# A change to a kernel

A Trainium2 kernel in raw Bass. Each change is traced through the code before it is run; then its result is given, and at the end why.

## The inputs

From the reference program:

~~~python
kernel_name = 'mk_gnn_preln_d2_gnn_r8_6b074a'
~~~

The reference program's inputs, by name, type and shape:

~~~text
x: float32 [1250, 512]
src: int32 [21250]
dst: int32 [21250]
edge_attr_128: float32 [21250, 128]
L0_gnn_Wl0: float32 [512, 512]
L0_gnn_bl0: float32 [512]
L0_gnn_Wr0: float32 [512, 512]
L0_gnn_Wl1: float32 [512, 512]
L0_gnn_bl1: float32 [512]
L0_gnn_Wr1: float32 [512, 512]
L1_gnn_W1: float32 [512, 640]
L1_gnn_b1: float32 [512]
L1_gnn_W2: float32 [512, 512]
L1_gnn_b2: float32 [512]
L1_gnn_W_ih: float32 [1536, 512]
L1_gnn_W_hh: float32 [1536, 512]
L1_gnn_b_ih: float32 [1536]
L1_gnn_b_hh: float32 [1536]
L1_gnn_gamma: float32 [512]
L1_gnn_beta: float32 [512]
L1_gnn_run_mean: float32 [512]
L1_gnn_run_var: float32 [512]
~~~

## The kernel

This version passes the check below. Parts that the changes do not touch are left out, as marked.

~~~python
import concourse.bass as bass
from concourse import mybir
from contextlib import ExitStack
P = 128
N = 1250
D = 512
ED = 128
E = 21250
NT = -(-N // P)
NP = NT * P
LAST = N - (NT - 1) * P
KC = D // P
ET = -(-E // P)
FULL = E // P
TAIL = E - FULL * P
U = 3
TC = 172
ROWS2 = ET - P
EPS = 1e-5
NG = 14
GT = 12
GP = GT // 2
NPAIR = (ET - 1) // 2
PAIRS_OF = [min(GP, NPAIR - g * GP) for g in range(NG)]
BASE_MAX = NP - P
NW = 10
GB = 5
EB = 4
MB = 3
JOBS = []
# ... lines 31 to 56 left out
JOB = {name: i for i, name in enumerate(JOBS)}
LN_CHUNKS = [(0, NT), (0, NT - 2), (NT - 2, NT)]
STAGED = ["Wl0", "Wr0", "Wl1", "Wr1", "W1a", "W2", "ih_r", "hh_r", "ih_n", "hh_n", "ih_z", "hh_z"]
LAST_JOB = {w: JOB[(w, KC - 1)] for w in STAGED}
LAST_JOB["W1a"] = JOB[("W1b", 0)]
SLOT = {"Wl0": "A", "Wr0": "B", "Wl1": "A", "Wr1": "B", "W1a": "A", "W1b": "E", "W2": "B", "ih_r": "A",
        "hh_r": "C", "ih_n": "B", "hh_n": "A", "ih_z": "C", "hh_z": "B"}
def build_gnn(nc, x, src, dst, edge_attr, Wl0, bl0, Wr0, Wl1, bl1, Wr1, W1, b1, W2, b2, W_ih, W_hh,
              b_ih, b_hh, gamma, beta, run_mean, run_var, out, p_table, h_stash, xh_stash):
    f32, f32r, f16, i32 = mybir.dt.float32, mybir.dt.float32r, mybir.dt.float16, mybir.dt.int32
    ALU, ACT, AX = mybir.AluOpType, mybir.ActivationFunctionType, mybir.AxisListType
# ... lines 68 to 71 left out
    with ExitStack() as ctx:
        KB = 1024
        top = [nc.sbuf_base + (-nc.sbuf_base) % 32]
        def region(nbytes):
            at = top[0]
            top[0] += nbytes
            assert top[0] <= nc.sbuf_usable_end, (top[0], nc.sbuf_usable_end)
            return at
        class Part:
            def __init__(self, start, nbytes):
                self.at, self.end = start, start + nbytes
            def __call__(self, name, shape, dt):
                size = mybir.dt.size(dt)
                for s in shape[1:]:
                    size *= s
                size += (-size) % 32
                t = nc.alloc_sbuf_tensor_at(name, shape, dt, offset=self.at)
                self.at += size
                assert self.at <= self.end, (name, self.at - self.end)
                return t
        def part(nbytes):
            return Part(region(nbytes), nbytes)
        misc = part(13 * KB + KB // 4)
        ident = misc("ident", [P, P], f32)
        iota = misc("iota", [P, P], f32)
# ... lines 97 to 115 left out
        base_b = misc("base_b", [P, NG], f32)
        dstR = misc("dstR", [P, NG * GT], f32)
        dstX = misc("dstX", [P, ET], f32)
        window = misc("window", [P, NW], f32)
        tab2 = misc("tab2", [1, 32], i32)
        sums = misc("sums", [P, 3, NT], f32)
        feat = part(40 * KB)
        feat_at = feat.at
# ... lines 124 to 134 left out
        AT = sage("AT", [P, NT, NP], f32)
# ... lines 136 to 156 left out
        gline = rows("gline", [P, 4], f32)
        gkey = rows("gkey", [P, NG * GT], f32)
        last_base = rows("last_base", [P, 1], f32)
# ... lines 160 to 166 left out
        line_i = rows("line_i", [1, 2, 32], i32)
        def inside(at, nbytes):
            return Part(big + int(at * KB), int(nbytes * KB))
        before = inside(0, 20)
        h2 = before("h2", [P, NT, D], f32)
        in_m = inside(0, 24)
        m = [in_m(f"m{j}", [P, 2 * D], f32) for j in range(MB)]
        Racc = inside(24, 22)("Racc", [P, KC, NP], f32)
        edge = inside(46, 24)
        ea = [edge(f"ea{j}", [P, 2, ED], f32) for j in range(EB)]
        eaT_hi = [edge(f"eaT_hi{j}", [P, 2 * P], f32r) for j in range(MB)]
        eaT_lo = [edge(f"eaT_lo{j}", [P, 2 * P], f32r) for j in range(MB)]
        hot = [edge(f"hot{j}", [P, 2 * P], f32) for j in range(MB)]
        Rtmp = [edge(f"Rtmp{j}", [P, D], f32) for j in range(2)]
        ones_f = edge("ones_f", [P, P], f32)
        diag = [edge(f"diag{j}", [P, P], f32) for j in range(2)]
        zeros = edge("zeros", [P, D], f16)
        RT_lo = inside(0, 20)("RT_lo", [P, KC, NP], f32r)
        RT_hi = inside(46, 20)("RT_hi", [P, KC, NP], f32r)
        in_ta = inside(20, 4)
# ... lines 187 to 194 left out
        u_lo = Part(x_at, 20 * KB)("u_lo", [P, NT, D], f32r)
        rn = Part(x_at, 20 * KB)("rn", [P, NT, D], f32)
        in_xs = Part(x_at, 20 * KB)
        gathered = [in_xs(f"gathered{j}", [P, 2 * D], f32) for j in range(GB)]
        tmps = part(12 * KB)
        tmp_at = tmps.at
        va = [tmps(f"va{j}", [P, D], f32) for j in range(2)]
# ... lines 202 to 219 left out
        ps = ctx.enter_context(nc.psum_tensor("ps", [P, 8 * D], f32))
        bank = [ps[:, b * D:(b + 1) * D] for b in range(8)]
# ... lines 222 to 224 left out
        names = """idx_zero idx_loaded x_loaded const ends_made tables ends_bcast tile_tables
            reach_made reach_T tab_ready tab2_ready hot_ready hot_used counts_done counts_out ln_stats ln_sqrt ln_ready
            h_made staged tr_pe tr_hi tr_lo u_done u_out sv_done z_made g_made x1_made
            h2_made p_done p_made xh_made h_stored xh_stored bias_loaded bias_sqrt
            u_lo u_whole sums_made
            ea_T ea_hi ea_lo q_done q_used m_made hot_made summed racc_zero
            R_out R_T R_added RT_hi RT_lo diag_made cntb_done cntb_out agg_done agg_f agg_hi agg_lo
            x_ea x_idx x_gathered x_T x_hi x_lo x_q x_add x_m x_hot x_summed x_R_out x_R_T x_R_added
            r_done r_sum r_made n_done n_hn n_mul n_bias n_sum n_made z_done z_sum z_gate z_diff z_mul
            z_base z_out dve_chain pool_chain gate gate_bias n_bias_loaded""".split()
        S = {n: ctx.enter_context(nc.semaphore("s_" + n)) for n in names}
        x_again = [ctx.enter_context(nc.semaphore(f"s_x_again{j}")) for j in range(2)]
        p_stored = [ctx.enter_context(nc.semaphore(f"s_p_stored{j}")) for j in range(2)]
        ea_loaded = [ctx.enter_context(nc.semaphore(f"s_ea_loaded{j}")) for j in range(EB)]
        p_gathered = [ctx.enter_context(nc.semaphore(f"s_p_gathered{j}")) for j in range(GB)]
        h_loaded = [ctx.enter_context(nc.semaphore(f"s_h_loaded{j}")) for j in range(2)]
        xh_loaded = [ctx.enter_context(nc.semaphore(f"s_xh_loaded{j}")) for j in range(2)]
        out_stored = [ctx.enter_context(nc.semaphore(f"s_out_stored{j}")) for j in range(2)]
        block = ctx.enter_context(nc.Block())
        class Visits:
            def __init__(self, eng):
                self.eng, self.base, self.at = eng, [], []
            def load(self, c):
                if not self.at:
                    self.at.append(self.eng.value_load(tab[0:1, 16:17], min_val=1, max_val=700))
                while len(self.base) <= c:
                    k = len(self.base)
                    self.base.append(self.eng.value_load(tab[0:1, k:k + 1], min_val=-U * 700, max_val=ET))
                    self.at.append(self.eng.value_load(tab[0:1, 17 + k:18 + k], min_val=2, max_val=700))
            def of(self, c):
                self.load(c)
                return self.base[c], self.at[c], self.at[c + 1]
        def first_tile(eng, v, base):
            return nc.s_assert_within(eng.snap(v * U + base), 0, TC - U,
                                      skip_runtime_bounds_check_because="the tile tables bound the visits")
        class Rest:
            def __init__(self, eng):
                self.eng = eng
                eng.wait_ge(S["tab2_ready"], 1)
                self.windows = eng.value_load(tab2[0:1, 0:1], min_val=1, max_val=NW)
                self.tiles = eng.value_load(tab2[0:1, 1:2], min_val=1, max_val=ET)
            def tile(self, i):
                return nc.s_assert_within(self.eng.snap(i * -1 + (ET - 1)), 0, ET - 1,
                                          skip_runtime_bounds_check_because="the loop counts the tiles")
        XE, XM, XG, XT = NPAIR % EB, NPAIR % MB, NPAIR % GB, NPAIR % 2
        XQ = psQ[XT][:, 0:D]
        XR = psQ[XT][:, D:2 * D]
        @block.sync
        def _(sp):
# ... lines 274 to 284 left out
            def stage_weights(w):
                if STAGED.index(w):
                    sp.wait_ge(S["tr_pe"], LAST_JOB[STAGED[STAGED.index(w) - 1]] + 1)
                rows_of = weight_rows[w]
                sp.dma_start(stage[:, :, 0:rows_of.shape[1]], rows_of.rearrange("(b p) k -> p b k", p=P))\
                  .then_inc(S["staged"], 16)
# ... lines 291 to 318 left out
            with sp.Fori(0, rest.windows) as w:
                with sp.Fori(0, rest.tiles) as i:
                    t = rest.tile(i)
# ... lines 322 to 349 left out
        def _(pool):
            chain = [0]
            def link(ins):
                chain[0] += 1
                ins.then_inc(S["pool_chain"], 1)
                pool.wait_ge(S["pool_chain"], chain[0])
# ... lines 356 to 381 left out
                pool.wait_ge(S["h2_made"], n + 1)
                pool.wait_ge(S["x1_made"], n + 1)
                pool.tensor_tensor(xt[:, n, :], x1[:, n, :], h2[:, n, :], ALU.add).then_inc(S["xh_made"], 1)
            pool.memset(zeros[:, :], 0.0)
            pool.memset(Racc[:, :, :], 0.0).then_inc(S["racc_zero"], 1)
            pool.wait_ge(S["xh_stored"], 16 * NT)
            pool.wait_ge(p_stored[0], 16 * (NT // 2))
            pool.wait_ge(p_stored[1], 16 * (NT // 2))
            for n in range(NPAIR):
                b = n % GB
                if n >= GB:
                    pool.wait_ge(S["m_made"], n - GB + 1)
                for j in range(2):
                    pool.indirect_dma_start(
# ... lines 396 to 398 left out
            rest = Rest(pool)
            pool.wait_ge(S["m_made"], NPAIR - GB + 1)
            with pool.Fori(0, rest.windows) as w:
                with pool.Fori(0, rest.tiles) as i:
                    v = w * ET + i
                    pool.wait_ge(S["x_summed"], v + 1)
                    pool.sem_inc(S["gate"], 1)
                    t = rest.tile(i)
                    pool.tensor_copy(idx[:, :], srcI[:, bass.ds(t, 1)]).then_inc(S["x_idx"], 1)
# ... lines 408 to 429 left out
        def _(act):
# ... lines 431 to 435 left out
            def ln_root(k):
                act.wait_ge(S["ln_stats"], k + 1)
                a, b = LN_CHUNKS[k]
                act.activation(ln[:, 1, a:b], ln[:, 0, a:b], ACT.Sqrt).then_inc(S["ln_sqrt"], 1)
            def hi_part(name, k):
                j = JOB[(name, k)]
                act.wait_ge(S["tr_pe"], j + 1)
                if name in ("h", "g", "h2"):
                    o = hT_hi[:, k, :]
                elif name == "W1b":
                    o = W1b_hi[:, :]
                else:
                    o = slot[SLOT[name]][0][:, k, :]
                i = psT[j % 2][:, :]
                act.activation(o, i, ACT.Copy).then_inc(S["tr_hi"], 1)
# ... lines 451 to 464 left out
            def make_h(c):
                if c < 2:
                    act.wait_ge(S["ln_ready"], 1)
                else:
                    act.wait_ge(S["tr_pe"], JOB[("h", c - 2)] + 1)
                act.activation(ht[c % 2][:, :], xt[:, c, :], ACT.Relu, bias=shift[:, c:c + 1],
                               scale=rstd[:, c:c + 1]).then_inc(S["h_made"], 1)
# ... lines 472 to 493 left out
            def u_out(layer, n):
                act.wait_ge(S["u_done"], layer * NT + n + 1)
                act.activation(u_hi[:, n, :], bank[n % 2], ACT.Copy).then_inc(S["u_out"], 1)
# ... lines 497 to 516 left out
            def reload_x(n):
                act.dma_start(ht[n % 2][0:P if n < NT - 1 else LAST, :], x[n * P:min((n + 1) * P, N), :])\
                   .then_inc(x_again[n % 2], 16)
# ... lines 520 to 532 left out
            def make_h2(n):
                act.activation(h2[:, n, :], x1[:, n, :], ACT.Relu, bias=shift[:, n:n + 1],
                               scale=rstd[:, n:n + 1]).then_inc(S["h2_made"], 1)
            def store_p(n):
                act.wait_ge(S["p_made"], n + 1)
                act.dma_start(p_table[n * P:(n + 1) * P, :], va[n % 2][:, :]).then_inc(p_stored[n % 2], 16)
            act.wait_ge(S["tab2_ready"], 1)
            def hi_of_edges(n):
                act.wait_ge(S["ea_T"], n + 1)
                if n >= MB:
                    act.wait_ge(S["q_done"], n - MB + 1)
                act.activation(eaT_hi[n % MB][:, :], psT[n % 2][:, 0:2 * P], ACT.Copy).then_inc(S["ea_hi"], 1)
            def relu_messages(n):
                act.wait_ge(S["q_used"], n + 1)
                if n >= MB:
                    act.wait_ge(S["summed"], n - MB + 1)
                act.activation(m[n % MB][:, :], gathered[n % GB][:, :], ACT.Relu).then_inc(S["m_made"], 1)
            def take_window(g):
                act.wait_ge(S["summed"], min(GP * (g + 1), NPAIR))
                if g >= 2:
                    act.wait_ge(S["R_T"], g - 1)
                act.activation(Rtmp[g % 2][:, :], bank[4], ACT.Copy).then_inc(S["R_out"], 1)
            make_h2(0)
            make_h2(1)
            for n in range(NT):
# ... lines 558 to 577 left out
            hi_of_edges(2)
            act.wait_ge(S["h_stored"], 16 * NT)
            for n in range(NPAIR):
                if n >= GP + 2 and (n - 2) % GP == 0:
                    take_window((n - 2) // GP - 1)
                if n + 3 < NPAIR:
                    hi_of_edges(n + 3)
                relu_messages(n)
            rest = Rest(act)
            act.wait_ge(S["q_done"], NPAIR - MB + 1)
            act.wait_ge(S["summed"], NPAIR - MB + 1)
            act.wait_ge(S["R_T"], NG - 1)
            with act.Fori(0, rest.windows) as w:
                with act.Fori(0, rest.tiles) as i:
                    v = w * ET + i
                    act.wait_ge(S["x_T"], v + 2)
                    act.activation(eaT_hi[XM][:, 0:P], psT[XT][:, 0:P], ACT.Copy).then_inc(S["x_hi"], 1)
                    act.wait_ge(S["x_add"], v + 1)
                    act.activation(m[XM][:, 0:D], gathered[XG][:, 0:D], ACT.Relu).then_inc(S["x_m"], 1)
                    act.wait_ge(S["x_summed"], v + 2)
                    act.activation(Rtmp[XT - 1][:, :], XR, ACT.Copy).then_inc(S["x_R_out"], 1)
            take_window(NG - 1)
            act.wait_ge(S["R_added"], NG)
            for i in range(6):
                nb, half = i // 2, i % 2
                w = min(D, NP - nb * D)
                act.activation(RT_hi[:, 2 * half:2 * half + 2, nb * D:nb * D + w],
                               Racc[:, 2 * half:2 * half + 2, nb * D:nb * D + w], ACT.Copy).then_inc(S["RT_hi"], 1)
            for i in range(3 * KC):
                nb, oc = i // KC, i % KC
                act.wait_ge(S["agg_f"], i + 1)
                act.wait_ge(S["agg_done"], KC * (nb + 1))
                w = min(D, NP - nb * D)
                act.activation(RT_hi[:, oc, nb * D:nb * D + w], ta[i % 2][:, 0:w], ACT.Copy).then_inc(S["agg_hi"], 1)
                if i == 3:
                    act.wait_ge(S["RT_lo"], 6)
                    for k in range(KC):
                        hi_part("hh_r", k)
# ... lines 616 to 637 left out
        def _(dve):
            chain = [0]
            def link(ins):
                chain[0] += 1
                ins.then_inc(S["dve_chain"], 1)
                dve.wait_ge(S["dve_chain"], chain[0])
# ... lines 644 to 693 left out
            dve.scalar_tensor_tensor(tab[0:1, 0:NT], line[0:1, 4, 15:15 + NT], -float(U), line[0:1, 0, 0:NT],
                                     ALU.mult, ALU.add).then_inc(S["tab_ready"], 1)
            link(dve.tensor_scalar(base_b[:, :], gends[:, 0, :], float(BASE_MAX), None, ALU.min))
            link(dve.tensor_tensor(gends[:, 2, :], gends[:, 1, :], base_b[:, :], ALU.subtract))
            link(dve.tensor_reduce(gline[:, 0:1], gends[:, 2, :], AX.X, ALU.max))
            link(dve.tensor_scalar(gline[:, 1:2], gline[:, 0:1], float(P - 1), None, ALU.is_le))
            dve.tensor_scalar(tab2[0:1, 0:1], gline[0:1, 1:2], float(1 - NW), float(NW), ALU.mult, ALU.add)
            dve.tensor_scalar(tab2[0:1, 1:2], gline[0:1, 1:2], float(1 - ET), float(ET), ALU.mult, ALU.add)
            dve.tensor_copy(tab2[0:1, 2:2 + NG], base_b[0:1, :])
            link(dve.tensor_tensor(last_base[:, :], base_b[:, NG - 1:NG], gline[:, 1:2], ALU.mult))
            dve.wait_ge(S["const"], 2)
            dve.tensor_copy(tab2[0:1, 16:16 + NW], window[0:1, :])
            link(dve.tensor_tensor(gkey[:, :].rearrange("p (g t) -> p g t", t=GT),
                                   dstF[:, 0:NG * GT].rearrange("p (g t) -> p g t", t=GT),
                                   base_b[:, :].unsqueeze(2).to_broadcast([P, NG, GT]), ALU.subtract))
            dve.tensor_copy(tab2[0:1, 16:17], last_base[0:1, :])
            dve.tensor_scalar(dstX[:, :], dstF[:, 0:ET], last_base[:, 0:1], None, ALU.subtract)
            link(dve.tensor_scalar(dstR[:, :], gkey[:, :], 1.0, gline[:, 1:2], ALU.add, ALU.mult))
            dve.tensor_scalar(dstR[:, :], dstR[:, :], 1.0, None, ALU.subtract).then_inc(S["tab2_ready"], 1)
            def ln_begin(k):
                a, b = LN_CHUNKS[k]
                dve.tensor_scalar(ln[:, 0, a:b], mv[:, a:b, 1], EPS, None, ALU.add).then_inc(S["ln_stats"], 1)
            def ln_finish(k):
                a, b = LN_CHUNKS[k]
                dve.wait_ge(S["ln_sqrt"], k + 1)
                link(dve.reciprocal(ln[:, 2, a:b], ln[:, 1, a:b]))
                link(dve.tensor_tensor(ln[:, 3, a:b], ln[:, 2, a:b], ln[:, 2, a:b], ALU.mult))
                link(dve.tensor_tensor(ln[:, 4, a:b], ln[:, 3, a:b], ln[:, 0, a:b], ALU.mult))
                link(dve.tensor_scalar(ln[:, 5, a:b], ln[:, 4, a:b], -0.5, 1.5, ALU.mult, ALU.add))
                link(dve.tensor_tensor(rstd[:, a:b], ln[:, 5, a:b], ln[:, 2, a:b], ALU.mult))
                dve.scalar_tensor_tensor(shift[:, a:b], mv[:, a:b, 0], -1.0, rstd[:, a:b], ALU.mult, ALU.mult)\
                   .then_inc(S["ln_ready"], 1)
            def lo_part(name, k):
                j = JOB[(name, k)]
                dve.wait_ge(S["tr_hi"], j + 1)
                if name in ("h", "g", "h2"):
                    hi, lo = (t[:, k, :] for t in (hT_hi, hT_lo))
                elif name == "W1b":
                    hi, lo = W1b_hi[:, :], W1b_lo[:, :]
                else:
                    hi, lo = (t[:, k, :] for t in slot[SLOT[name]])
                i = psT[j % 2][:, :]
                dve.tensor_tensor(lo, i, hi.bitcast(f32), ALU.subtract).then_inc(S["tr_lo"], 1)
# ... lines 737 to 765 left out
            def u_whole(layer):
                dve.wait_ge(S["u_lo"], (layer + 1) * NT)
                with dve.If(exact > 0):
                    for n in range(NT):
                        dve.tensor_tensor(u_all[:, n, :], u_hi[:, n, :].bitcast(f32), u_lo[:, n, :].bitcast(f32),
                                          ALU.add)
                dve.drain().then_inc(S["u_whole"], 1)
            def u_lo_of(layer, n):
                dve.wait_ge(S["u_out"], layer * NT + n + 1)
                dve.tensor_tensor(u_lo[:, n, :], bank[n % 2], u_hi[:, n, :].bitcast(f32), ALU.subtract)\
                   .then_inc(S["u_lo"], 1)
# ... lines 777 to 795 left out
            def sage_sum(layer, n):
                dve.wait_ge(S["sv_done"], layer * NT + n + 1)
                if layer == 0 and n >= 2:
                    dve.wait_ge(S["g_made"], n - 1)
                link(dve.tensor_tensor(va[n % 2][:, :], bank[4 + n % 2], (bl0_b, bl1_b)[layer][:, :], ALU.add))
                dve.scalar_tensor_tensor(za[n % 2][:, :], bank[2 + n % 2], rcnt[:, n:n + 1], va[n % 2][:, :],
                                         ALU.mult, ALU.add).then_inc(S["z_made"], 1)
# ... lines 803 to 814 left out
            def stats(n):
                dve.wait_ge(S["x1_made"], n + 1)
                link(dve.bn_stats(bn6[:, n, :], x1[:, n, :]))
                return dve.bn_aggr(mv[:, n, :], bn6[:, n, :])
# ... lines 819 to 835 left out
            def lo_of_edges(n):
                dve.wait_ge(S["ea_hi"], n + 1)
                if n >= MB:
                    dve.wait_ge(S["q_done"], n - MB + 1)
                dve.tensor_tensor(eaT_lo[n % MB][:, :], psT[n % 2][:, 0:2 * P], eaT_hi[n % MB][:, :].bitcast(f32),
                                  ALU.subtract).then_inc(S["ea_lo"], 1)
            def add_gathered(n):
                dve.wait_ge(S["q_done"], n + 1)
                dve.wait_ge(p_gathered[n % GB], 32 * (n // GB + 1))
                dve.tensor_tensor(gathered[n % GB][:, :], psQ[n % 2], gathered[n % GB][:, :], ALU.add)\
                   .then_inc(S["q_used"], 1)
            def one_hot(n):
                if n >= MB:
                    dve.wait_ge(S["summed"], n - MB + 1)
                for j in range(2):
                    last = dve.tensor_scalar(hot[n % MB][:, j * P:(j + 1) * P], iota[:, :],
                                             dstR[:, 2 * n + j:2 * n + j + 1], None, ALU.is_equal)
                last.then_inc(S["hot_made"], 1)
            def add_window(g):
                base = dve.value_load(tab2[0:1, 2 + g:3 + g], min_val=0, max_val=BASE_MAX)
                dve.wait_ge(S["R_T"], g + 1)
                if g:
                    dve.wait_ge(S["R_added"], g)
                else:
                    dve.wait_ge(S["racc_zero"], 1)
                o = Racc[:, :, bass.ds(base, P)]
                dve.tensor_tensor(o, bank[5].rearrange("p (k n) -> p k n", k=KC), o, ALU.add).then_inc(S["R_added"], 1)
            def diagonal(c):
                if c >= 2:
                    dve.wait_ge(S["cntb_done"], c - 1)
                dve.tensor_scalar(diag[c % 2][:, :], ident[:, :], cnt[:, c:c + 1], None, ALU.mult)\
                   .then_inc(S["diag_made"], 1)
            def cntb_copy(q):
                w = min(D, NP - q * D)
                dve.wait_ge(S["cntb_done"], min(NT, KC * (q + 1)))
                dve.tensor_copy(cntb[:, q * D:q * D + w], bank[(3, 4, 2)[q]][:, 0:w]).then_inc(S["cntb_out"], 1)
            lo_part("h2", 0)
            lo_part("h2", 1)
            dve.memset(ones_f[:, :], 1.0).then_inc(S["diag_made"], 1)
            diagonal(0)
            link(stats(NT - 1))
# ... lines 877 to 899 left out
            lo_of_edges(0)
            lo_of_edges(1)
            lo_of_edges(2)
            for n in range(NPAIR):
                add_gathered(n)
                one_hot(n)
                if n + 3 < NPAIR:
                    lo_of_edges(n + 3)
                if n >= GP + 2 and (n - 2) % GP == 0:
                    add_window((n - 2) // GP - 1)
            rest = Rest(dve)
            dve.wait_ge(S["q_done"], NPAIR - MB + 1)
            dve.wait_ge(S["R_added"], NG - 1)
            dve.wait_ge(S["summed"], NPAIR - MB + 1)
            with dve.Fori(0, rest.windows) as w:
                at = dve.value_load(tab2[0:1, bass.ds(dve.snap(w + 16), 1)], min_val=0, max_val=BASE_MAX)
                with dve.Fori(0, rest.tiles) as i:
                    v = w * ET + i
                    t = rest.tile(i)
                    dve.tensor_scalar(hot[XM][:, 0:P], iota[:, :], window[:, bass.ds(w, 1)], dstX[:, bass.ds(t, 1)],
                                      ALU.add, ALU.is_equal).then_inc(S["x_hot"], 1)
                    dve.wait_ge(S["x_hi"], v + 1)
                    dve.tensor_tensor(eaT_lo[XM][:, 0:P], psT[XT][:, 0:P], eaT_hi[XM][:, 0:P].bitcast(f32),
                                      ALU.subtract).then_inc(S["x_lo"], 1)
                    dve.wait_ge(S["x_q"], v + 1)
                    dve.wait_ge(S["x_gathered"], v * 16 + 16)
                    dve.tensor_tensor(gathered[XG][:, 0:D], XQ, gathered[XG][:, 0:D], ALU.add).then_inc(S["x_add"], 1)
                    dve.wait_ge(S["x_R_T"], v + 1)
                    o = Racc[:, :, bass.ds(at, P)]
                    dve.tensor_tensor(o, XR.rearrange("p (k n) -> p k n", k=KC), o, ALU.add)\
                       .then_inc(S["x_R_added"], 1)
                    dve.wait_ge(S["x_R_added"], v + 2)
            add_window(NG - 1)
            for i in range(6):
                nb, half = i // 2, i % 2
                w = min(D, NP - nb * D)
                dve.wait_ge(S["RT_hi"], i + 1)
                dve.tensor_tensor(RT_lo[:, 2 * half:2 * half + 2, nb * D:nb * D + w],
                                  Racc[:, 2 * half:2 * half + 2, nb * D:nb * D + w],
                                  RT_hi[:, 2 * half:2 * half + 2, nb * D:nb * D + w].bitcast(f32), ALU.subtract)\
                   .then_inc(S["RT_lo"], 1)
            def agg_lo(i):
                nb, oc = i // KC, i % KC
                w = min(D, NP - nb * D)
                dve.wait_ge(S["agg_hi"], i + 1)
                dve.tensor_tensor(RT_lo[:, oc, nb * D:nb * D + w], ta[i % 2][:, 0:w],
                                  RT_hi[:, oc, nb * D:nb * D + w].bitcast(f32), ALU.subtract)\
                   .then_inc(S["agg_lo"], 1)
# ... lines 948 to 971 left out
            def n_sum(n):
                dve.wait_ge(S["n_bias"], n + 1)
                if n >= 2:
                    dve.wait_ge(S["n_made"], n - 1)
                dve.tensor_tensor(te[n % 2][:, :], bank[2 + n % 2], ta[n % 2][:, :], ALU.add).then_inc(S["n_sum"], 1)
# ... lines 977 to 1012 left out
        def _(pe):
# ... lines 1014 to 1045 left out
            def product(o, lhs, rhs, start=True, stop=True):
                for kc in range(KC):
                    for p, (a, b) in enumerate(((0, 0), (0, 1), (1, 0))):
                        last = pe.matmul(o, lhs[a](kc), rhs[b](kc), start=start and kc == 0 and p == 0,
                                         stop=stop and kc == KC - 1 and p == 2)
                return last
            def nodes(t, n):
                if t is RT:
                    return tuple((lambda kc, y=y: y[:, kc, n * P:(n + 1) * P]) for y in t)
                return tuple((lambda kc, y=y: y[:, n, kc * P:(kc + 1) * P]) for y in t)
            def weights(name):
                return tuple((lambda kc, y=y: y[:, kc, :]) for y in slot[SLOT[name]])
# ... lines 1058 to 1064 left out
            for c in range(NT):
                if c >= 2:
                    pe.wait_ge(S["counts_out"], c - 1)
                A = psA[c % 2]
# ... lines 1069 to 1087 left out
            def product_u(layer, n):
                i = layer * NT + n
                if i >= 2:
                    pe.wait_ge(S["u_lo"], i - 1)
                pe.wait_ge(S["tr_lo"], JOB[(("h", "g")[layer], n)] + 1)
                product(bank[n % 2], nodes(hT, n), weights(f"Wl{layer}")).then_inc(S["u_done"], 1)
# ... lines 1094 to 1142 left out
            def transpose_edges(n):
                b = n % EB
                pe.wait_ge(ea_loaded[b], 16 * (n // EB + 1))
                if n >= 2:
                    pe.wait_ge(S["ea_lo"], n - 1)
                for j in range(2):
                    last = pe.transpose(psT[n % 2][:, j * P:(j + 1) * P], ea[b][:, j, :], ident[:, :])
                last.then_inc(S["ea_T"], 1)
            def multiply_edges(n):
                hi, lo = eaT_hi[n % MB], eaT_lo[n % MB]
                pe.wait_ge(S["ea_lo"], n + 1)
                if n >= 2:
                    pe.wait_ge(S["q_used"], n - 1)
                for j in range(2):
                    o, e = psQ[n % 2][:, j * D:(j + 1) * D], slice(j * P, (j + 1) * P)
                    pe.matmul(o, hi[:, e], W1b_hi[:, :], start=True, stop=False)
                    pe.matmul(o, hi[:, e], W1b_lo[:, :], start=False, stop=False)
                    last = pe.matmul(o, lo[:, e], W1b_hi[:, :], start=False, stop=True)
                last.then_inc(S["q_done"], 1)
            def sum_messages(n):
                g, i = n // GP, n % GP
                pe.wait_ge(S["m_made"], n + 1)
                pe.wait_ge(S["hot_made"], n + 1)
                if i == 0 and g:
                    pe.wait_ge(S["R_out"], g)
                for j in range(2):
                    last = pe.matmul(bank[4], hot[n % MB][:, j * P:(j + 1) * P], m[n % MB][:, j * D:(j + 1) * D],
                                     start=i == 0 and j == 0, stop=i == PAIRS_OF[g] - 1 and j == 1)
                last.then_inc(S["summed"], 1)
            def turn_window(g):
                pe.wait_ge(S["R_out"], g + 1)
                if g:
                    pe.wait_ge(S["R_added"], g)
                for b in range(KC):
                    last = pe.transpose(bank[5][:, b * P:(b + 1) * P], Rtmp[g % 2][:, b * P:(b + 1) * P], ident[:, :])
                last.then_inc(S["R_T"], 1)
            pe.sem_inc(S["x_T"], 1)
            pe.sem_inc(S["x_summed"], 1)
            pe.sem_inc(S["x_R_added"], 1)
            def job_h2(n):
                pe.wait_ge(S["h2_made"], n + 1)
                job("h2", n)
            job_h2(0)
            for n in range(NT):
# ... lines 1187 to 1193 left out
                product(bank[n % 2], nodes(hT, n), weights("W1a")).then_inc(S["p_done"], 1)
                pe.wait_ge(S["diag_made"], n + 2)
                pe.matmul(bank[(3, 4, 2)[n // KC]][:, (n % KC) * P:(n % KC + 1) * P], ones_f[:, :],
                          diag[n % 2][:, :], start=True, stop=True).then_inc(S["cntb_done"], 1)
            for k in range(KC):
                job("ih_r", k)
# ... lines 1200 to 1202 left out
            pe.wait_ge(S["p_made"], NT)
            pe.wait_ge(S["cntb_out"], 3)
            multiply_edges(0)
            transpose_edges(2)
            for n in range(NPAIR):
                if n + 3 < NPAIR:
                    transpose_edges(n + 3)
                if n + 1 < NPAIR:
                    multiply_edges(n + 1)
                if n >= GP + 2 and (n - 2) % GP == 0:
                    turn_window((n - 2) // GP - 1)
                if n >= 2:
                    sum_messages(n - 2)
            rest = Rest(pe)
            pe.wait_ge(S["ea_lo"], NPAIR - 1)
            pe.wait_ge(S["q_used"], NPAIR - 1)
            with pe.Fori(0, rest.windows) as w:
                with pe.Fori(0, rest.tiles) as i:
                    v = w * ET + i
                    pe.wait_ge(S["x_ea"], v * 16 + 16)
                    pe.transpose(psT[XT][:, 0:P], ea[XE][:, 0, :], ident[:, :]).then_inc(S["x_T"], 1)
                    pe.wait_ge(S["x_lo"], v + 1)
                    pe.matmul(XQ, eaT_hi[XM][:, 0:P], W1b_hi[:, :], start=True, stop=False)
                    pe.matmul(XQ, eaT_hi[XM][:, 0:P], W1b_lo[:, :], start=False, stop=False)
                    pe.matmul(XQ, eaT_lo[XM][:, 0:P], W1b_hi[:, :], start=False, stop=True).then_inc(S["x_q"], 1)
                    pe.wait_ge(S["x_m"], v + 1)
                    pe.wait_ge(S["x_hot"], v + 1)
                    pe.wait_ge(S["x_R_added"], v + 1)
                    pe.matmul(XR, hot[XM][:, 0:P], m[XM][:, 0:D], start=True, stop=True).then_inc(S["x_summed"], 1)
                    pe.wait_ge(S["x_R_out"], v + 1)
                    for b in range(KC):
                        last = pe.transpose(XR[:, b * P:(b + 1) * P], Rtmp[XT - 1][:, b * P:(b + 1) * P], ident[:, :])
                    last.then_inc(S["x_R_T"], 1)
            sum_messages(NPAIR - 2)
            sum_messages(NPAIR - 1)
            turn_window(NG - 1)
            w2 = slot[SLOT["W2"]]
            for i in range(3 * KC):
                nb, oc = i // KC, i % KC
                w = min(D, NP - nb * D)
                if oc == 0:
                    pe.wait_ge(S["RT_lo"], 2 * (nb + 1))
                if i >= 6:
                    pe.wait_ge(S["agg_f"], i - 5)
                product(bank[i % 6][:, 0:w], tuple((lambda kc, y=y: y[:, kc, oc * P:(oc + 1) * P]) for y in w2),
                        tuple((lambda kc, y=y: y[:, kc, nb * D:nb * D + w]) for y in RT)).then_inc(S["agg_done"], 1)
                if 4 <= i < 4 + KC:
                    job("hh_r", i - 4)
            def r_state(n):
                if n >= 2:
                    pe.wait_ge(S["r_sum"], n - 1)
                product(bank[n % 2], nodes(hT, n), weights("hh_r"), stop=False)
            pe.wait_ge(S["tr_lo"], LAST_JOB["hh_r"] + 1)
            pe.wait_ge(S["agg_f"], 8)
            r_state(0)
            r_state(1)
# ... lines 1259 to 1266 left out
            def n_input(n):
                if n >= 2:
                    pe.wait_ge(S["n_sum"], n - 1)
                product(bank[2 + n % 2], nodes(RT, n), weights("ih_n"))
# ... lines 1271 to 1281 left out
            def z_input(n):
                if n >= 2:
                    pe.wait_ge(S["z_sum"], n - 1)
                product(bank[n % 2], nodes(RT, n), weights("ih_z"), stop=False)
# ... lines 1286 to 1295 left out
_INS = ['x', 'src', 'dst', 'edge_attr_128', 'L0_gnn_Wl0', 'L0_gnn_bl0', 'L0_gnn_Wr0', 'L0_gnn_Wl1', 'L0_gnn_bl1',
        'L0_gnn_Wr1', 'L1_gnn_W1', 'L1_gnn_b1', 'L1_gnn_W2', 'L1_gnn_b2', 'L1_gnn_W_ih', 'L1_gnn_W_hh',
        'L1_gnn_b_ih', 'L1_gnn_b_hh', 'L1_gnn_gamma', 'L1_gnn_beta', 'L1_gnn_run_mean', 'L1_gnn_run_var']
def kernel(**inputs):
# ... lines 1300 to 1305 left out
    for name in _INS:
        a = _np.ascontiguousarray(inputs[name])
        arrays[f"in_{name}"] = a
        args.append(nc.dram_tensor(f"in_{name}", a.shape, _mybir.dt.from_np(a.dtype), kind="ExternalInput").ap())
    f32 = _mybir.dt.float32
    args.append(nc.dram_tensor("out_0", (N, D), f32, kind="ExternalOutput").ap())
    args.append(nc.dram_tensor("p_table", (NP, D), f32, kind="Internal").ap())
    args.append(nc.dram_tensor("h_stash", (P, NT, D), f32, kind="Internal").ap())
    args.append(nc.dram_tensor("xh_stash", (P, NT, D), f32, kind="Internal").ap())
# ... lines 1315 to 1318 left out
~~~

## The check

Each version is built for the chip and then run in the instruction-level simulator with its race detector on. The run must end, and the outputs must be finite and agree with the reference within bounds. A version can fail by a data race, a semaphore race, a deadlock, NaN or inf, wrong values, a read of memory that it has not written, or a refusal by the build. The simulator fills memory that was never written with NaN and refuses most reads of bytes that still belong to an earlier tile.

## Change 1, to the kernel above

~~~diff
--- before.py
+++ after.py
@@ -17,14 +17,15 @@
 TC = 172
 ROWS2 = ET - P
 EPS = 1e-5
-NG = 14
-GT = 12
+GT = 6
+NG = -(-ET // GT)
 GP = GT // 2
+W = 64
 NPAIR = (ET - 1) // 2
 PAIRS_OF = [min(GP, NPAIR - g * GP) for g in range(NG)]
-BASE_MAX = NP - P
+BASE_MAX = NP - W
 NW = 10
-GB = 5
+GB = 6
 EB = 4
 MB = 3
 JOBS = []
@@ -117,7 +118,7 @@
         dstR = misc("dstR", [P, NG * GT], f32)
         dstX = misc("dstX", [P, ET], f32)
         window = misc("window", [P, NW], f32)
-        tab2 = misc("tab2", [1, 32], i32)
+        tab2 = misc("tab2", [1, 48], i32)
         sums = misc("sums", [P, 3, NT], f32)
         feat = part(40 * KB)
         feat_at = feat.at
@@ -171,16 +172,16 @@
         h2 = before("h2", [P, NT, D], f32)
         in_m = inside(0, 24)
         m = [in_m(f"m{j}", [P, 2 * D], f32) for j in range(MB)]
+        gathered = [in_m("gathered0", [P, 2 * D], f32)]
         Racc = inside(24, 22)("Racc", [P, KC, NP], f32)
         edge = inside(46, 24)
         ea = [edge(f"ea{j}", [P, 2, ED], f32) for j in range(EB)]
         eaT_hi = [edge(f"eaT_hi{j}", [P, 2 * P], f32r) for j in range(MB)]
         eaT_lo = [edge(f"eaT_lo{j}", [P, 2 * P], f32r) for j in range(MB)]
-        hot = [edge(f"hot{j}", [P, 2 * P], f32) for j in range(MB)]
-        Rtmp = [edge(f"Rtmp{j}", [P, D], f32) for j in range(2)]
+        hot = [edge(f"hot{j}", [P, GT * W], f32) for j in range(2)]
+        x_hot = edge("x_hot", [P, P], f32)
         ones_f = edge("ones_f", [P, P], f32)
         diag = [edge(f"diag{j}", [P, P], f32) for j in range(2)]
-        zeros = edge("zeros", [P, D], f16)
         RT_lo = inside(0, 20)("RT_lo", [P, KC, NP], f32r)
         RT_hi = inside(46, 20)("RT_hi", [P, KC, NP], f32r)
         in_ta = inside(20, 4)
@@ -195,7 +196,7 @@
         u_lo = Part(x_at, 20 * KB)("u_lo", [P, NT, D], f32r)
         rn = Part(x_at, 20 * KB)("rn", [P, NT, D], f32)
         in_xs = Part(x_at, 20 * KB)
-        gathered = [in_xs(f"gathered{j}", [P, 2 * D], f32) for j in range(GB)]
+        gathered += [in_xs(f"gathered{j}", [P, 2 * D], f32) for j in range(1, GB)]
         tmps = part(12 * KB)
         tmp_at = tmps.at
         va = [tmps(f"va{j}", [P, D], f32) for j in range(2)]
@@ -228,8 +229,8 @@
             h2_made p_done p_made xh_made h_stored xh_stored bias_loaded bias_sqrt
             u_lo u_whole sums_made
             ea_T ea_hi ea_lo q_done q_used m_made hot_made summed racc_zero
-            R_out R_T R_added RT_hi RT_lo diag_made cntb_done cntb_out agg_done agg_f agg_hi agg_lo
-            x_ea x_idx x_gathered x_T x_hi x_lo x_q x_add x_m x_hot x_summed x_R_out x_R_T x_R_added
+            R_added RT_hi RT_lo diag_made cntb_done cntb_out agg_done agg_f agg_hi agg_lo
+            x_ea x_idx x_gathered x_T x_hi x_lo x_q x_add x_m x_hot x_summed x_R_added
             r_done r_sum r_made n_done n_hn n_mul n_bias n_sum n_made z_done z_sum z_gate z_diff z_mul
             z_base z_out dve_chain pool_chain gate gate_bias n_bias_loaded""".split()
         S = {n: ctx.enter_context(nc.semaphore("s_" + n)) for n in names}
@@ -382,7 +383,6 @@
                 pool.wait_ge(S["h2_made"], n + 1)
                 pool.wait_ge(S["x1_made"], n + 1)
                 pool.tensor_tensor(xt[:, n, :], x1[:, n, :], h2[:, n, :], ALU.add).then_inc(S["xh_made"], 1)
-            pool.memset(zeros[:, :], 0.0)
             pool.memset(Racc[:, :, :], 0.0).then_inc(S["racc_zero"], 1)
             pool.wait_ge(S["xh_stored"], 16 * NT)
             pool.wait_ge(p_stored[0], 16 * (NT // 2))
@@ -547,11 +547,6 @@
                 if n >= MB:
                     act.wait_ge(S["summed"], n - MB + 1)
                 act.activation(m[n % MB][:, :], gathered[n % GB][:, :], ACT.Relu).then_inc(S["m_made"], 1)
-            def take_window(g):
-                act.wait_ge(S["summed"], min(GP * (g + 1), NPAIR))
-                if g >= 2:
-                    act.wait_ge(S["R_T"], g - 1)
-                act.activation(Rtmp[g % 2][:, :], bank[4], ACT.Copy).then_inc(S["R_out"], 1)
             make_h2(0)
             make_h2(1)
             for n in range(NT):
@@ -578,15 +573,12 @@
             hi_of_edges(2)
             act.wait_ge(S["h_stored"], 16 * NT)
             for n in range(NPAIR):
-                if n >= GP + 2 and (n - 2) % GP == 0:
-                    take_window((n - 2) // GP - 1)
                 if n + 3 < NPAIR:
                     hi_of_edges(n + 3)
                 relu_messages(n)
             rest = Rest(act)
             act.wait_ge(S["q_done"], NPAIR - MB + 1)
             act.wait_ge(S["summed"], NPAIR - MB + 1)
-            act.wait_ge(S["R_T"], NG - 1)
             with act.Fori(0, rest.windows) as w:
                 with act.Fori(0, rest.tiles) as i:
                     v = w * ET + i
@@ -594,9 +586,6 @@
                     act.activation(eaT_hi[XM][:, 0:P], psT[XT][:, 0:P], ACT.Copy).then_inc(S["x_hi"], 1)
                     act.wait_ge(S["x_add"], v + 1)
                     act.activation(m[XM][:, 0:D], gathered[XG][:, 0:D], ACT.Relu).then_inc(S["x_m"], 1)
-                    act.wait_ge(S["x_summed"], v + 2)
-                    act.activation(Rtmp[XT - 1][:, :], XR, ACT.Copy).then_inc(S["x_R_out"], 1)
-            take_window(NG - 1)
             act.wait_ge(S["R_added"], NG)
             for i in range(6):
                 nb, half = i // 2, i % 2
@@ -696,17 +685,17 @@
             link(dve.tensor_scalar(base_b[:, :], gends[:, 0, :], float(BASE_MAX), None, ALU.min))
             link(dve.tensor_tensor(gends[:, 2, :], gends[:, 1, :], base_b[:, :], ALU.subtract))
             link(dve.tensor_reduce(gline[:, 0:1], gends[:, 2, :], AX.X, ALU.max))
-            link(dve.tensor_scalar(gline[:, 1:2], gline[:, 0:1], float(P - 1), None, ALU.is_le))
+            link(dve.tensor_scalar(gline[:, 1:2], gline[:, 0:1], float(W - 1), None, ALU.is_le))
             dve.tensor_scalar(tab2[0:1, 0:1], gline[0:1, 1:2], float(1 - NW), float(NW), ALU.mult, ALU.add)
             dve.tensor_scalar(tab2[0:1, 1:2], gline[0:1, 1:2], float(1 - ET), float(ET), ALU.mult, ALU.add)
             dve.tensor_copy(tab2[0:1, 2:2 + NG], base_b[0:1, :])
-            link(dve.tensor_tensor(last_base[:, :], base_b[:, NG - 1:NG], gline[:, 1:2], ALU.mult))
+            link(dve.tensor_scalar(last_base[:, :], base_b[:, NG - 1:NG], float(NP - P), gline[:, 1:2], ALU.min, ALU.mult))
             dve.wait_ge(S["const"], 2)
-            dve.tensor_copy(tab2[0:1, 16:16 + NW], window[0:1, :])
+            dve.tensor_copy(tab2[0:1, 32:32 + NW], window[0:1, :])
             link(dve.tensor_tensor(gkey[:, :].rearrange("p (g t) -> p g t", t=GT),
                                    dstF[:, 0:NG * GT].rearrange("p (g t) -> p g t", t=GT),
                                    base_b[:, :].unsqueeze(2).to_broadcast([P, NG, GT]), ALU.subtract))
-            dve.tensor_copy(tab2[0:1, 16:17], last_base[0:1, :])
+            dve.tensor_copy(tab2[0:1, 32:33], last_base[0:1, :])
             dve.tensor_scalar(dstX[:, :], dstF[:, 0:ET], last_base[:, 0:1], None, ALU.subtract)
             link(dve.tensor_scalar(dstR[:, :], gkey[:, :], 1.0, gline[:, 1:2], ALU.add, ALU.mult))
             dve.tensor_scalar(dstR[:, :], dstR[:, :], 1.0, None, ALU.subtract).then_inc(S["tab2_ready"], 1)
@@ -844,22 +833,24 @@
                 dve.wait_ge(p_gathered[n % GB], 32 * (n // GB + 1))
                 dve.tensor_tensor(gathered[n % GB][:, :], psQ[n % 2], gathered[n % GB][:, :], ALU.add)\
                    .then_inc(S["q_used"], 1)
-            def one_hot(n):
-                if n >= MB:
-                    dve.wait_ge(S["summed"], n - MB + 1)
-                for j in range(2):
-                    last = dve.tensor_scalar(hot[n % MB][:, j * P:(j + 1) * P], iota[:, :],
-                                             dstR[:, 2 * n + j:2 * n + j + 1], None, ALU.is_equal)
-                last.then_inc(S["hot_made"], 1)
+            def one_hots(g):
+                if g >= 2:
+                    dve.wait_ge(S["summed"], GP * (g - 1))
+                t = 2 * PAIRS_OF[g]
+                dve.tensor_tensor(hot[g % 2][:, 0:t * W].rearrange("p (t n) -> p t n", t=t),
+                                  iota[:, 0:W].unsqueeze(1).to_broadcast([P, t, W]),
+                                  dstR[:, g * GT:g * GT + t].unsqueeze(2).to_broadcast([P, t, W]),
+                                  ALU.is_equal).then_inc(S["hot_made"], 1)
             def add_window(g):
                 base = dve.value_load(tab2[0:1, 2 + g:3 + g], min_val=0, max_val=BASE_MAX)
-                dve.wait_ge(S["R_T"], g + 1)
+                dve.wait_ge(S["summed"], min(GP * (g + 1), NPAIR))
                 if g:
                     dve.wait_ge(S["R_added"], g)
                 else:
                     dve.wait_ge(S["racc_zero"], 1)
-                o = Racc[:, :, bass.ds(base, P)]
-                dve.tensor_tensor(o, bank[5].rearrange("p (k n) -> p k n", k=KC), o, ALU.add).then_inc(S["R_added"], 1)
+                o = Racc[:, :, bass.ds(base, W)]
+                dve.tensor_tensor(o, bank[4 + g % 2][:, 0:KC * W].rearrange("p (k n) -> p k n", k=KC), o, ALU.add)\
+                   .then_inc(S["R_added"], 1)
             def diagonal(c):
                 if c >= 2:
                     dve.wait_ge(S["cntb_done"], c - 1)
@@ -900,23 +891,25 @@
             lo_of_edges(0)
             lo_of_edges(1)
             lo_of_edges(2)
+            one_hots(0)
             for n in range(NPAIR):
                 add_gathered(n)
-                one_hot(n)
+                if n % GP == 1 and n // GP + 1 < NG:
+                    one_hots(n // GP + 1)
                 if n + 3 < NPAIR:
                     lo_of_edges(n + 3)
-                if n >= GP + 2 and (n - 2) % GP == 0:
-                    add_window((n - 2) // GP - 1)
+                if n >= GP and n % GP == GP - 1:
+                    add_window(n // GP - 1)
             rest = Rest(dve)
             dve.wait_ge(S["q_done"], NPAIR - MB + 1)
             dve.wait_ge(S["R_added"], NG - 1)
             dve.wait_ge(S["summed"], NPAIR - MB + 1)
             with dve.Fori(0, rest.windows) as w:
-                at = dve.value_load(tab2[0:1, bass.ds(dve.snap(w + 16), 1)], min_val=0, max_val=BASE_MAX)
+                at = dve.value_load(tab2[0:1, bass.ds(dve.snap(w + 32), 1)], min_val=0, max_val=NP - P)
                 with dve.Fori(0, rest.tiles) as i:
                     v = w * ET + i
                     t = rest.tile(i)
-                    dve.tensor_scalar(hot[XM][:, 0:P], iota[:, :], window[:, bass.ds(w, 1)], dstX[:, bass.ds(t, 1)],
+                    dve.tensor_scalar(x_hot[:, :], iota[:, :], window[:, bass.ds(w, 1)], dstX[:, bass.ds(t, 1)],
                                       ALU.add, ALU.is_equal).then_inc(S["x_hot"], 1)
                     dve.wait_ge(S["x_hi"], v + 1)
                     dve.tensor_tensor(eaT_lo[XM][:, 0:P], psT[XT][:, 0:P], eaT_hi[XM][:, 0:P].bitcast(f32),
@@ -924,7 +917,7 @@
                     dve.wait_ge(S["x_q"], v + 1)
                     dve.wait_ge(S["x_gathered"], v * 16 + 16)
                     dve.tensor_tensor(gathered[XG][:, 0:D], XQ, gathered[XG][:, 0:D], ALU.add).then_inc(S["x_add"], 1)
-                    dve.wait_ge(S["x_R_T"], v + 1)
+                    dve.wait_ge(S["x_summed"], v + 2)
                     o = Racc[:, :, bass.ds(at, P)]
                     dve.tensor_tensor(o, XR.rearrange("p (k n) -> p k n", k=KC), o, ALU.add)\
                        .then_inc(S["x_R_added"], 1)
@@ -1162,20 +1155,18 @@
             def sum_messages(n):
                 g, i = n // GP, n % GP
                 pe.wait_ge(S["m_made"], n + 1)
-                pe.wait_ge(S["hot_made"], n + 1)
-                if i == 0 and g:
-                    pe.wait_ge(S["R_out"], g)
+                if i == 0:
+                    pe.wait_ge(S["hot_made"], g + 1)
+                    if g >= 2:
+                        pe.wait_ge(S["R_added"], g - 1)
                 for j in range(2):
-                    last = pe.matmul(bank[4], hot[n % MB][:, j * P:(j + 1) * P], m[n % MB][:, j * D:(j + 1) * D],
-                                     start=i == 0 and j == 0, stop=i == PAIRS_OF[g] - 1 and j == 1)
+                    h = hot[g % 2][:, (2 * i + j) * W:(2 * i + j + 1) * W]
+                    for b in range(KC):
+                        last = pe.matmul(bank[4 + g % 2][:, b * W:(b + 1) * W],
+                                         m[n % MB][:, j * D + b * P:j * D + (b + 1) * P], h,
+                                         start=i == 0 and j == 0 and b == 0,
+                                         stop=i == PAIRS_OF[g] - 1 and j == 1 and b == KC - 1)
                 last.then_inc(S["summed"], 1)
-            def turn_window(g):
-                pe.wait_ge(S["R_out"], g + 1)
-                if g:
-                    pe.wait_ge(S["R_added"], g)
-                for b in range(KC):
-                    last = pe.transpose(bank[5][:, b * P:(b + 1) * P], Rtmp[g % 2][:, b * P:(b + 1) * P], ident[:, :])
-                last.then_inc(S["R_T"], 1)
             pe.sem_inc(S["x_T"], 1)
             pe.sem_inc(S["x_summed"], 1)
             pe.sem_inc(S["x_R_added"], 1)
@@ -1209,10 +1200,8 @@
                     transpose_edges(n + 3)
                 if n + 1 < NPAIR:
                     multiply_edges(n + 1)
-                if n >= GP + 2 and (n - 2) % GP == 0:
-                    turn_window((n - 2) // GP - 1)
-                if n >= 2:
-                    sum_messages(n - 2)
+                if n >= 1:
+                    sum_messages(n - 1)
             rest = Rest(pe)
             pe.wait_ge(S["ea_lo"], NPAIR - 1)
             pe.wait_ge(S["q_used"], NPAIR - 1)
@@ -1228,14 +1217,11 @@
                     pe.wait_ge(S["x_m"], v + 1)
                     pe.wait_ge(S["x_hot"], v + 1)
                     pe.wait_ge(S["x_R_added"], v + 1)
-                    pe.matmul(XR, hot[XM][:, 0:P], m[XM][:, 0:D], start=True, stop=True).then_inc(S["x_summed"], 1)
-                    pe.wait_ge(S["x_R_out"], v + 1)
                     for b in range(KC):
-                        last = pe.transpose(XR[:, b * P:(b + 1) * P], Rtmp[XT - 1][:, b * P:(b + 1) * P], ident[:, :])
-                    last.then_inc(S["x_R_T"], 1)
-            sum_messages(NPAIR - 2)
+                        last = pe.matmul(XR[:, b * P:(b + 1) * P], m[XM][:, b * P:(b + 1) * P], x_hot[:, :],
+                                         start=b == 0, stop=b == KC - 1)
+                    last.then_inc(S["x_summed"], 1)
             sum_messages(NPAIR - 1)
-            turn_window(NG - 1)
             w2 = slot[SLOT["W2"]]
             for i in range(3 * KC):
                 nb, oc = i // KC, i % KC
~~~

### Trace

1. The diff, hunk by hunk.
 - Constants: GT 12 to 6, NG 14 to ceil(ET/6), new W=64, BASE_MAX = NP-W, GB 5 to 6.
 - `tab2` grows to 48 words. `gathered0` moves to `in_m`; the other five stay in `in_xs`.
 - `hot` becomes two buffers of GT*W, `x_hot` is new, `Rtmp` and `zeros` go.
 - Semaphores R_out, R_T, x_R_out and x_R_T go. The memset of `zeros` goes.
 - ScalarE: `take_window`, its calls and the R_T wait go.
 - VectorE tables: threshold W-1, `last_base` clipped to NP-P, window words moved to `tab2[32:42]`.
 - VectorE: `one_hots(g)` replaces `one_hot(n)`. `add_window` reads `bank[4 + g % 2]` and is called at other values of n. The rest loop uses `x_hot` and `x_summed`.
 - TensorE: `sum_messages` writes the transposed sum directly, `turn_window` goes, and the rest loop does four matmuls into XR.

2. Numbers. E=21250 gives 166 full tiles and 2 edges over, so ET=167 and NPAIR=83. NG = ceil(167/6) = 28 and GP = 3. PAIRS_OF is 3 for g=0..26 and 83-81=2 for g=27. NG*GT is 168, as before, so `dstR` and `gkey` keep their size. Pairs cover tiles 0..165, and tile 166 belongs to the rest loop.

3. `tab2`: words 0 and 1 are the rest loop's counts of windows and tiles, 2..29 bases and 32..41 windows. The reads `2+g` (at most 29) and `w+32` (at most 41) stay inside 48, with no overlap. `misc` grows by 64 bytes for `base_b` and 64 for `tab2`; its total cannot be formed from the printed lines.

4. Space in `edge`: ea 4096, eaT_hi 3072, eaT_lo 3072, hot 2*1536=3072, x_hot 512, ones_f 512, diag 1024. That is 15360 of 24576. `in_m` holds 12288+4096=16384 of 24576. `in_xs` holds 5*4096=20480, exactly 20 KiB. All fit.

5. Does the moved `gathered0` disturb something? It lies at bytes 12288..16383 of `big`, which is `h2[:, 6:8, :]`. Pool's first gather waits for `xh_stored` and both `p_stored`. Those cover Pool's add and, through `p_done`, the transposes of `h2`. ScalarE also waits `act.wait_ge(S["h_stored"], 16 * NT)` before writing `m`, which aliases the same `h2`; Pool has no printed wait on `h_stored`. If the DMA to `h_stash` reads `h2`, the gather of pair 0 may be unordered with it. The Trainium skill's DMA page says that two DMAs are ordered only through a completion semaphore. The store's issuing lines are left out, so this race remains possible, not established.

6. Last base: `min(base, 1152) * flag`. With base at most 1152, the offset is at most 63 on the fast path. With base above 1152, the largest is 1249-1152=97. Both lie below 128, and `at` is loaded with maximum 1152. On the slow path the flag makes it 0, matching window 0. This closes.

7. `one_hots(g)`: three-dimensional operands [P,t,64], with two SBUF inputs broadcast by step 0, legal for VectorE. For g=2 it waits for summed at least 3, so group 0 has finished with `hot[0]`. For g=27 it waits for 78, the end of group 25. It is called at n=1,4,...,79 for g=1..27, and g=0 before the loop; at n=82 the condition `28 < 28` is false. All 28 are made. TensorE's wait for `hot_made` g+1 is met, each call coming before the group's first sum needs it.

8. PSUM sums: each group has one bank with `start` only on its very first matmul, which clears the bank's bits. The later column blocks of 64 then overwrite and afterwards accumulate. The PSUM page of the Trainium skill describes this idiom for disjoint columns. The output is [128, 64] with K=128 edges, four blocks of 256 columns in all, within one bank. Banks 4 and 5 alternate. Group g waits for `R_added` at least g-1, the read of group g-2. `cntb_out` 3 covers the earlier use of bank 4.

9. Main-loop progress. At n=4 VectorE waits in `one_hots(2)` for summed 3. TensorE issues `sum_messages(2)` at its n=3, after `multiply_edges(4)`, which needs ea_lo 5 (made by VectorE at n=1) and q_used 3 (made at n=2). ScalarE makes m 3 from q_used 3. No cycle at this point. At n=5, `add_window(0)` waits for the same 3.

10. How many windows does the loop add? The call is `if n >= GP and n % GP == GP - 1: add_window(n // GP - 1)`. With n in 0..82:
 - n=2 is excluded by n >= 3;
 - n=5 gives window 0;
 - n=8 gives window 1;
 - n=41 gives window 12;
 - n=80 gives 26-1 = 25;
 - n=81 has remainder 0 and n=82 has remainder 1, so neither calls.
 The count is (80-5)/3+1 = 26, windows 0..25. The next call would need n=83, which the loop never reaches.

11. Which wait relies on that count? Straight after the loop stands `dve.wait_ge(S["R_added"], NG - 1)`, that is 27. The printed increments of `R_added` are only in `add_window`, on VectorE itself. The remaining printed call, `add_window(NG - 1)`, stands behind the wait. So the value is 26 and the wait needs 27. The old constants balance: n=8,14,...,80 is 13 calls, and NG-1 was 13. The new schedule lacks window 26.

12. Can another engine supply it? `R_added` is a distinct semaphore from `x_R_added`, to which `pe.sem_inc` gives its extra one. TensorE, ScalarE and Pool only wait on `R_added` in the printed lines. TensorE's main-loop waits top out at 26 for g=27, so it gets past them, reaches the rest loop and stops at `x_lo`, which VectorE never makes. ScalarE gets past `x_T` and stops at `x_add`. The stall is independent of data, since it comes before any run-time loop. Even with this wait out of the way, `add_window(27)` would itself wait for 27, and window 26 would never be added.

13. Rest loop for its own sake: XM=83%3=2, XG=83%6=5, XT=1. Pool waits for m_made 78, which is pair 77 in slot 5. `x_hot` is rewritten only after VectorE has seen `x_summed` v+2, and XR is read after the same wait; TensorE rewrites XR after `x_R_added` v+1, offset by the initial one. These orders hold, though execution does not reach them.

14. Weighing. The missing window 26 halts VectorE on its own queue on every schedule and every input, entirely from printed lines. The `gathered0` overlap comes earlier in time and would be a race if the left-out store reads `h2` without other ordering, but it rests on unseen lines. The certain fault ranks first: a deadlock at the `R_added` wait of 27, where only 26 arrive.

Verdict before the run: it deadlocks (chance of passing: 2 in 100).

### Result

The version deadlocked.

~~~text
DeadlockException: Deadlock detected!
simulate(): machine quiescent with 12 timeline(s) still parked — deadlock:
  Core 0: DVE waits for an instruction of its own.
  The program has branches, so an instruction said to be still to come may never run.
  Core 0: DVE is stuck at I-4871 (EventSemaphore, just after kernel.py:266): s_R_added (Sem150) is 26 and must be >= 27. DVE I-4949 (TensorTensor, kernel.py:852) would add 1, but comes 28 instructions after this wait, on the same engine.
  Core 0: SP is stuck at I-465 (DMACopy, kernel.py:329): s_RT_lo (Sem152) is 0 and must be >= 6. DVE I-4955 (TensorTensor, kernel.py:930) would add 1, but comes 29 instructions after I-4871, where DVE is stuck; 5 more instructions would add to it.
  Core 0: PE is stuck at I-9626 (Matmult, kernel.py:1214): s_x_lo (Sem165) is 0 and must be >= 1. DVE I-4917 (TensorTensor, kernel.py:915) would add 1, but comes 13 instructions after I-4871, where DVE is stuck.
  Core 0: ACT is stuck at I-2481 (Activation, kernel.py:588): s_x_add (Sem167) is 0 and must be >= 1. DVE I-4924 (TensorTensor, kernel.py:919) would add 1, but comes 15 instructions after I-4871, where DVE is stuck.
  Core 0:
~~~

## Trying a fix

Steps 10 and 11 found this fault: VectorE parks with `s_R_added` at 26 where 27 is needed, since window 26 has no call. The missing `add_window(NG - 2)` belongs before the wait; lowering the wait would leave its sum out of `Racc`.

~~~diff
--- before.py
+++ after.py
@@ -903,4 +903,5 @@
             rest = Rest(dve)
             dve.wait_ge(S["q_done"], NPAIR - MB + 1)
+            add_window(NG - 2)
             dve.wait_ge(S["R_added"], NG - 1)
             dve.wait_ge(S["summed"], NPAIR - MB + 1)
~~~

Window 26 needs `summed` 81, which TensorE reaches with `sum_messages(80)` at n=81, before its rest loop, and `R_added` 26, already there. It supplies 27, and the final call supplies 28. No space is added. The rest loop and tail now run for the first time. The likely remaining risk is the gather into `gathered0` over `h2`, whose order with the store rests on left-out lines; the first run reported no race there. Chance of passing: 83 in 100.

The patched version passed the check.

The run confirms that window 26 was the missing call and that the added line lets the tail finish; the patched version was not run on a chip. The patch cures the fault and gives up no part of the change. Widening the loop's condition would also do. On "lowering the wait would leave its sum out of `Racc`": it would first stall again, as `add_window(NG - 1)` itself waits for 27. The `gathered0` risk was a guess at left-out lines.

## Why change 1 failed

An engine runs its queue in order, so a wait can count only increments that stand ahead of it or come from another engine. The Trainium skill's PSUM page calls VectorE's queue strict FIFO. Before the change, the loop's number of `add_window` calls and `NG - 1` agreed, at 13 each; after it the loop makes 26 calls and the wait asks for 27. A chip would be harmed too, since the wait stands ahead of its only further increment; this was not run there.

The trace in hindsight. The verdict before the run was right, and steps 10 and 11 decided it. Step 12 correctly placed TensorE at `x_lo` and ScalarE at `x_add`. Two phrases in step 12 are loose. It says that Pool waits on `R_added`, but no printed Pool line uses that semaphore. It also says that the stall comes before any run-time loop, which the printed lines show only for the rest loops: `Visits` and `first_tile` point to earlier run-time loops in lines left out. Neither changes the count or the verdict. Step 5 rested on left-out lines, the store to `h_stash`; the failing run stopped without reporting a race there, and the patched version passed with the same `gathered0` placement, so the simulator does not object, while a chip run is not shown. Step 3 left the `misc` total open, and the build accepted it.

To carry over. When a change alters group size or the iterations at which a software-pipelined loop does its deferred work, list the first and last firing iteration, count the calls, and compare with the wait that follows the loop and with the calls left for the tail.
